# A change to a kernel

A Trainium2 kernel in Tile. Each change is traced through the code before it is run; then its result is given, and at the end why.

## The inputs

From the reference program:

~~~python
kernel_name = 'mk_gnn_resnorm_d4_gnn_r32_0a8a3d'
~~~

The reference program's inputs, by name, type and shape:

~~~text
x: float32 [3125, 256]
src: int32 [50000]
dst: int32 [50000]
edge_attr_10: float32 [50000, 10]
edge_attr_4: float32 [50000, 4]
L0_gnn_w_in: float32 [256, 256]
L0_gnn_b_in: float32 [256]
L0_gnn_ln1_g: float32 [2, 256]
L0_gnn_ln1_b: float32 [2, 256]
L0_gnn_ln2_g: float32 [2, 256]
L0_gnn_ln2_b: float32 [2, 256]
L0_gnn_wq: float32 [2, 256, 256]
L0_gnn_bq: float32 [2, 256]
L0_gnn_wk: float32 [2, 256, 256]
L0_gnn_bk: float32 [2, 256]
L0_gnn_wv: float32 [2, 256, 256]
L0_gnn_bv: float32 [2, 256]
L0_gnn_wo: float32 [2, 256, 256]
L0_gnn_bo: float32 [2, 256]
L0_gnn_w1: float32 [2, 256, 1024]
L0_gnn_b1: float32 [2, 1024]
L0_gnn_w2: float32 [2, 1024, 256]
L0_gnn_b2: float32 [2, 256]
L1_gnn_W: float32 [256, 64]
L1_gnn_Wl: float32 [4, 64]
L1_gnn_Wr: float32 [4, 64]
L1_gnn_b: float32 [64]
L2_gnn_W1: float32 [256, 256]
L2_gnn_b1: float32 [256]
L2_gnn_W2: float32 [256, 256]
L2_gnn_b2: float32 [256]
L2_gnn_a: float32 [1]
L3_gnn_w_00_0: float32 [64, 64]
L3_gnn_w_11_0: float32 [64, 64]
L3_gnn_w_01_1: float32 [64, 64]
L3_gnn_w_10_1: float32 [64, 64]
L3_gnn_fc_w1: float32 [10, 64]
L3_gnn_fc_w2: float32 [64, 1]
~~~

## The kernel

This version passes the check below. Parts that the changes do not touch are left out, as marked.

~~~python
import math
from contextlib import ExitStack
import concourse.bass as bass
import concourse.tile as tile
from concourse import mybir
from concourse.masks import make_identity
F32 = mybir.dt.float32
I32 = mybir.dt.int32
I16 = mybir.dt.int16
BF16 = mybir.dt.bfloat16
AF = mybir.ActivationFunctionType
ALU = mybir.AluOpType
AX = mybir.AxisListType
PSUM = bass.MemoryType.PSUM
DRAM = bass.MemoryType.DRAM
P = 128
D = 256
N = 3125
NN = 25
NP = NN * P
E = 50000
NT = 391
EP = NT * P
G = 5
NC = 16
TC = 25
CE = TC * P
H = 8
DH = D // H
FF = 1024
LAYERS = 2
H1, D1 = 4, 64
# ... lines 33 to 37 left out
NHI, NLO = NP // 64, 64
# ... lines 39 to 41 left out
CAP = S * P
SL = 8
W = 40
ER = 408
EL = ER * P
# ... lines 47 to 54 left out
RS = 1280
# ... lines 56 to 62 left out
class General:
    def __init__(self, ctx, tc, a, shared):
# ... lines 65 to 67 left out
        self.dram = ctx.enter_context(tc.tile_pool(name="dram", bufs=1, space=DRAM))
# ... lines 69 to 137 left out
    def sort(self, key_i, key_f, row_pool, tag):
# ... lines 139 to 141 left out
        with tc.tile_pool(name="so1", bufs=1) as cp:
# ... lines 143 to 148 left out
            ones = cp.tile([NHI, NLO], F32, name="ones")
# ... lines 150 to 189 left out
            before = cp.tile([P, NT], F32, name="before")
# ... lines 191 to 244 left out
    def order(self, table, width, span, tag):
        nc, k = self.nc, self.keep
        o = Order()
        o.rows = k.tile([P, NT, width], F32, name="rows_" + tag)
# ... lines 249 to 301 left out
    def edge_sums(self, o, table, width, load, mult, extra=None):
        nc, tc = self.nc, self.tc
        to = table[:EP, :].rearrange("(p j) f -> p j f", p=P)
        with tc.tile_pool(name="es", bufs=2) as sp, \
                tc.tile_pool(name="esk", bufs=2, space=PSUM) as pk, \
                tc.tile_pool(name="eso", bufs=3, space=PSUM) as po:
            for j0, n in GROUPS:
# ... lines 309 to 318 left out
                for i in range(n):
                    acc = po.tile([P, 512], F32, name="acc")
# ... lines 321 to 333 left out
    def node_sums(self, o, table, last, t, out, width, sbuf, psum):
# ... lines 335 to 339 left out
        acc = psum.tile([P, width], F32, name="carry")
# ... lines 341 to 344 left out
    def chunk_keys(self, o):
        nc, tc = self.nc, self.tc
        rows = self.dram.tile([NC * TC, P], F32, name="key_rows")
# ... lines 348 to 437 left out
    def qkv(self, l, h, s_self):
# ... lines 439 to 442 left out
        with tc.tile_pool(name="qkv1", bufs=1) as cp, tc.tile_pool(name="qkv", bufs=2) as sp, \
# ... lines 444 to 457 left out
            for t in range(NN):
# ... lines 459 to 476 left out
                scores = nc.vector.tensor_reduce(s_self[:, t, :], qk.rearrange("p (h d) -> p h d", d=DH),
                                                 AX.X, ALU.add)
        return (q_tab, k_tab, v_tab), scores
    def attention_block(self, l, h, s_self, tables, o, key_rows):
        nc, tc, a = self.nc, self.tc, self.a
        q_tab, k_tab, v_tab = tables
        scale = 1.0 / math.sqrt(DH)
        W = D + H
        sums = self.sums_table(f"att{l}", W + H, (W, -BIG))
        with ExitStack() as at:
            ep = at.enter_context(tc.tile_pool(name="att2", bufs=1))
# ... lines 488 to 528 left out
        with ExitStack() as at:
# ... lines 530 to 541 left out
            with tc.tile_pool(name="agg1", bufs=1) as gp, tc.tile_pool(name="agg", bufs=2) as sp, \
# ... lines 543 to 556 left out
                rz = gp.tile([P, NN, H], F32, name="rz")
# ... lines 558 to 622 left out
    def layer0(self, h, s_self, tables, o):
        nc, tc = self.nc, self.tc
        key_rows = self.chunk_keys(o)
        for l in range(LAYERS):
            if l:
                tables, _ = self.qkv(l, h, s_self)
# ... lines 629 to 642 left out
    def layer1(self, o):
        nc, tc, a = self.nc, self.tc, self.a
        W = D + H1
# ... lines 646 to 691 left out
        with tc.tile_pool(name="l1n1", bufs=1) as cp, tc.tile_pool(name="l1n", bufs=2) as sp, \
# ... lines 693 to 697 left out
            bf = b.rearrange("p h d -> p (h d)")
            mv = cp.tile([P, NN, 2], F32, name="mv_x")
            for t in range(NN):
                res = sp.tile([P, W], F32, name="res1")
                self.node_sums(o, sums, last, t, res, W, sp, pp)
                rz = sp.tile([P, H1], F32, name="rz1")
                nc.vector.tensor_scalar(rz, res[:, D:], 1e-12, None, op0=ALU.max)
                nc.vector.reciprocal(rz, rz)
                y = sp.tile([P, D], F32, name="y1")
# ... lines 707 to 710 left out
                neg = sp.tile([P, D], F32, name="neg")
# ... lines 712 to 732 left out
    def prelu(self, out, y, slope, sp):
        nc = self.nc
        neg = sp.tile([P, D], F32, name="neg2")
        nc.vector.tensor_scalar(neg, y, 0.0, slope, op0=ALU.min, op1=ALU.mult)
        nc.vector.scalar_tensor_tensor(out, y, 0.0, neg, op0=ALU.max, op1=ALU.add)
    def layer2(self, by_src, by_dst):
        nc, tc, a = self.nc, self.tc, self.a
        with tc.tile_pool(name="l2", bufs=1) as lp:
# ... lines 741 to 848 left out
    def run(self, out):
# ... lines 850 to 852 left out
        with tc.tile_pool(name="h", bufs=1) as hp:
            h = hp.tile([P, NN, D], F32, name="h")
            s_self = hp.tile([P, NN, H], F32, name="s_self")
            with tc.tile_pool(name="ed", bufs=1) as ep:
# ... lines 857 to 874 left out
                tables, scores = self.qkv(0, h, s_self)
# ... lines 876 to 898 left out
class Sorted(General):
# ... lines 900 to 946 left out
        for n, rows, dt in (("d", self.dst_rows, I16), ("s", self.src_rows, I32)):
# ... lines 948 to 952 left out
    def counts(self, k, cp, sp, raw):
# ... lines 954 to 965 left out
        nc.vector.scalar_tensor_tensor(code, d, float(NP), src, op0=ALU.mult, op1=ALU.add)
        more = cp.tile([P, NT], BF16, name="more")
        seen = cp.tile([P, NT], BF16, name="seen")
# ... lines 969 to 984 left out
        nc.vector.tensor_scalar(away, seen, 0.0, None, op0=ALU.is_gt)
        pad = cp.tile([P, NT], F32, name="pad")
        nc.vector.tensor_scalar(pad, d, float(NP), None, op0=ALU.is_ge)
        nc.vector.tensor_max(away, away, pad)
        behind = cp.tile([P, NT], F32, name="behind")
        nc.gpsimd.iota(behind, pattern=[[1, NT]], base=NP * NP, channel_multiplier=NT,
                       allow_small_or_imprecise_dtypes=True)
# ... lines 992 to 995 left out
    def clear(self, z, c):
        rows = self.mat[:NP * NP, :].rearrange("(p c) o -> p (c o)", p=P)
# ... lines 998 to 1000 left out
    def zeros(self):
        z = self.keep.tile([P, ZB], BF16, name="zmat")
        self.nc.vector.memset(z, 0.0)
        self.mat = self.dram.tile([NP * NP + EP, 1], BF16, name="mat")
        return z
    def fill(self, put, j, behind=None):
# ... lines 1007 to 1039 left out
    def load_qkv(self, l, cp):
# ... lines 1041 to 1055 left out
        def fold(pp):
            rows = cp.tile([P, D // P, P], F32, name="ln_rows")
# ... lines 1058 to 1067 left out
    def layernorm(self, sp, out, src, gain=None, bias=None):
        nc = self.nc
        mv = sp.tile([P, 2], F32, name="mv")
        self.stats(sp, src, mv)
        r = sp.tile([P, 1], F32, name="rstd")
        nc.scalar.activation(r, mv[:, 1:2], AF.Sqrt, bias=self.eps)
        nc.vector.reciprocal(r, r)
        nc.vector.tensor_scalar(out, src, mv[:, 0:1], r, op0=ALU.subtract, op1=ALU.mult)
        if gain is not None:
            nc.vector.tensor_mul(out, out, gain)
            nc.vector.tensor_add(out, out, bias)
# ... lines 1079 to 1087 left out
        nc.scalar.activation(out, src, AF.Identity, scale=r, bias=m)
# ... lines 1089 to 1115 left out
    def project_all(self, w, xs, wi, b, z, sp, ip, pp, mp, beside):
# ... lines 1117 to 1136 left out
        self.qkv_rows(w, NN - 1, last, sp, pp, mp)
        for t in range(NN - LATE, NN):
            self.edges_of(t)
    def scales(self, sp, mv, n):
        nc = self.nc
        r = sp.tile([P, GP], F32, name="rstd")
        nc.scalar.activation(r[:, :n], mv[:, :n, 1], AF.Sqrt, bias=self.eps)
        yield
        nc.vector.reciprocal(r[:, :n], r[:, :n])
# ... lines 1146 to 1148 left out
    def feed(self, hs, tiles, w, nxt, sp, hp, tp, mp):
        nc, n = self.nc, len(tiles)
        K = range(D // P)
        def turned(out, src):
            t = tp.tile([P, D // P, P], F32, name="xt_p")
            for k in K:
                nc.tensor.transpose(t[:, k, :], src[:, k * P:(k + 1) * P], self.ident)
            nc.scalar.copy(out, t)
# ... lines 1157 to 1159 left out
        r, m = yield from self.scales(sp, mv, n)
        xn = hp.tile([P, GP, D], F32, name="xn3")
        for i in range(n):
            nc.scalar.activation(xn[:, i, :], hs[:, i, :], AF.Identity, scale=r[:, i:i + 1], bias=m[:, i:i + 1])
        yield
        xt = hp.tile([P, D // P, GP, P], F32, name="xt2")
        for i in range(n):
            turned(xt[:, :, i, :], xn[:, i, :])
            yield
        hid = hp.tile([P, FF // P, GP * P], F32, name="hid")
        for f in range(FF // P):
            y_p = mp.tile([P, 2 * D], F32, name="mm")
# ... lines 1172 to 1174 left out
            nc.scalar.activation(hid[:, f, :n * P], y_p[:, :n * P], AF.Gelu, bias=w.b1[:, f:f + 1])
            yield
# ... lines 1177 to 1181 left out
        for i, u in enumerate(tiles):
            h = hs[:, i, :]
            nc.vector.tensor_add(h, h, w.b2)
            y_p = mp.tile([P, 2 * D], F32, name="mm")
            for f in range(FF // P):
                nc.tensor.matmul(y_p[:, :D], hid[:, f, i * P:(i + 1) * P], w.w2[:, f, :],
                                 start=(f == 0), stop=(f == FF // P - 1))
                if f == FF // P // 2 - 1:
                    yield
# ... lines 1191 to 1196 left out
            yield
        r, m = yield from self.scales(sp, mv, n)
        xn = hp.tile([P, GP, D], F32, name="xn3")
        for i, u in enumerate(tiles):
            nc.scalar.activation(xn[:, i, :], hs[:, i, :], AF.Identity, scale=r[:, i:i + 1], bias=m[:, i:i + 1])
            if nxt is None:
                nc.sync.dma_start(self.h[u * P:(u + 1) * P, :], xn[:, i, :])
        yield
        if nxt is None:
            l1 = self.l1
            for i, u in enumerate(tiles):
                xt = sp.tile([P, D // P, P], F32, name="xt")
                turned(xt, xn[:, i, :])
                yield
                y_p = mp.tile([P, 2 * D], F32, name="mm")
                for k in K:
                    nc.tensor.matmul(y_p[:, :D1 + 2 * H1], xt[:, k, :], l1.w[:, k, :], start=(k == 0), stop=(k == 1))
                yt_p = mp.tile([P, 2 * D], F32, name="mm")
# ... lines 1215 to 1219 left out
                nc.scalar.copy(yt, yt_p[:D1, :P])
                nc.sync.dma_start(l1.yt[:, u * P:(u + 1) * P], yt)
                yield
            return
        for i, u in enumerate(tiles):
            xt = sp.tile([P, D // P, P], F32, name="xt")
            turned(xt, xn[:, i, :])
            yield
            y = hp.tile([P, 3 * D], F32, name="qkv")
            for c0, c in ((0, 2 * D), (2 * D, D)):
                y_p = mp.tile([P, 2 * D], F32, name="mm")
# ... lines 1231 to 1233 left out
                if c0 == 0:
                    q = hp.tile([P, 3, D], BF16, name="q3")
                    nc.scalar.copy(q[:, 0, :], y[:, :D])
                yield
# ... lines 1238 to 1240 left out
            nc.scalar.copy(q[:, 1, :], rest)
# ... lines 1242 to 1246 left out
            yield
    def attend(self, l, qw):
        tc, a, plain = self.tc, self.a, self.nc
        nc = self.nc = InOrder(tc)
        scale = 1.0 / math.sqrt(DH)
        L, KV = D + H, 2 * D + H
        with ExitStack() as at:
            pool = lambda n, b, **k: at.enter_context(tc.tile_pool(name=n, bufs=b, **k))
            kp, op, ep, sp, hp = pool("kv", 7), pool("ohp", 3), pool("oht", 2), pool("sm", 2), pool("hidp", 1)
            qp, ap = pool("qe", 2, space=PSUM), pool("acc", 2, space=PSUM)
            ep2, tp = pool("te", 1, space=PSUM), pool("tp", 1, space=PSUM)
            mp = pool("mm", 2, space=PSUM)
            work, tiles, group, behind_all = [], {}, [], [None]
            def pump(n):
                while work and n:
                    try:
                        next(work[0])
                        n -= 1
                    except StopIteration:
                        work.pop(0)
            def fetch(t, i):
                if t < NN and i < len(self.parts_of(t)):
                    s0, n = self.parts_of(t)[i]
                    kv = kp.tile([P, PARTS[0][1], KV], F32, name="kv")
                    for s in range(n):
                        last = self.gather(kv[:, s, :2 * D], qw.kv, self.src[:, t, s0 + s:s0 + s + 1])
                    tiles[t].kv.append(kv)
                    behind_all[0] = last
                    return last
            def start(t):
# ... lines 1277 to 1282 left out
                s.keys = ep.tile([P, CAP], I16, name="keys", bufs=1)
# ... lines 1284 to 1288 left out
            def members(t):
# ... lines 1290 to 1292 left out
                s.oht = ep.tile([P, CAP], BF16, name="oht")[:, :s.n * P]
# ... lines 1294 to 1297 left out
            def scores(t):
                s = tiles[t]
                s.sc = sp.tile([P, S, H], F32, name="sc")[:, :s.n]
                for i, (h0, hn) in enumerate(self.parts_of(t)):
                    kv = s.kv[i]
                    for s0 in range(0, hn, 2):
                        n = min(2, hn - s0)
                        qe = qp.tile([P, 2, D], F32, name="qe")
                        for u in range(n):
                            for k in range(3):
                                nc.tensor.matmul(qe[:, u, :], s.slots[:, h0 + s0 + u, :], s.q[:, k, :],
                                                 start=(k == 0), stop=(k == 2))
                        nc.vector.tensor_mul(kv[:, s0:s0 + n, :D], kv[:, s0:s0 + n, :D], qe[:, :n, :])
                    nc.vector.tensor_reduce(s.sc[:, h0:h0 + hn, :],
                                            kv[:, :hn, :D].rearrange("p s (h d) -> p s h d", d=DH),
                                            AX.X, ALU.add)
                    if l == 0 and i == 0:
                        before = ep2.tile([P, S, 3 * H], F32, name="te")
                        nc.tensor.matmul(before[:, 0, :1], self.lower, self.deg[:, t:t + 1], start=True, stop=True)
                    if l == 0 and i == 1:
                        nc.vector.tensor_copy(self.row[:, t:t + 1], before[:, 0, :1])
                    pump(1)
                edges = self.scores[t % 2]
                nc.sync.dma_start(edges[:s.n * P, :].rearrange("(p s) h -> p s h", s=s.n), s.sc)
                behind = fetch(t + 1, 0) or behind_all[0]
                for c in range(FILLED[l] + t * FILL[l], FILLED[l] + (t + 1) * FILL[l]):
                    self.fill(self.put0[:, c:c + 1], c, behind)
                s.mine = sp.tile([P, W, H], F32, name="mine")
                behind_all[0] = nc.gpsimd.indirect_dma_start(
                    out=s.mine.rearrange("p w h -> p (w h)"), out_offset=None, in_=edges,
                    in_offset=bass.IndirectOffsetOnAxis(ap=self.row[:, t:t + 1], axis=0))
                s.vt = sp.tile([P, D], F32, name="vt")
                nc.sync.dma_start(s.vt, qw.kv[t * P:(t + 1) * P, D:])
            def maxima(t):
# ... lines 1332 to 1335 left out
                nc.vector.tensor_add(s.mine, s.mine, pen[:, :, None].to_broadcast([P, W, H]))
# ... lines 1337 to 1351 left out
                nc.scalar.activation(s.cs, s.cs, AF.Exp, scale=scale)
            def weights(t):
# ... lines 1354 to 1358 left out
                for i, (h0, hn) in enumerate(self.parts_of(t)):
                    nc.scalar.activation(s.kv[i][:, :hn, 2 * D:], s.sc[:, h0:h0 + hn, :], AF.Exp, scale=scale)
                for i, (h0, hn) in enumerate(self.parts_of(t)):
                    oh = op.tile([P, PARTS[0][1], P], F32, name="oh")
                    nc.vector.tensor_tensor(oh[:, :hn], self.iota[:, None, :].to_broadcast([P, hn, P]),
                                            self.key[:, t, h0:h0 + hn, None].to_broadcast([P, hn, P]),
                                            op=ALU.is_equal)
                    s.oh.append(oh)
            def values(t, i):
# ... lines 1368 to 1370 left out
                h0, hn = self.parts_of(t)[i]
                kv = s.kv[i]
                if i == 0:
                    s.acc = ap.tile([P, L], F32, name="acc")
                v = kv[:, :hn, D:2 * D].rearrange("p s (h d) -> p s h d", d=DH)
                nc.vector.tensor_mul(v, v, kv[:, :hn, 2 * D:, None].to_broadcast([P, hn, H, DH]))
                for u in range(hn):
                    nc.tensor.matmul(s.acc, s.oh[i][:, u, :], kv[:, u, D:], start=(h0 + u == 0), stop=(h0 + u == s.n - 1))
                fetch(t + 2, i + 1) if i + 1 < len(PARTS) else None
            def normal(t):
                s = tiles[t]
                rz = sp.tile([P, H], F32, name="rz")
                nc.vector.tensor_add(rz, s.cs, s.acc[:, D:])
                nc.vector.reciprocal(rz, rz)
                has = sp.tile([P, 1], F32, name="has")
                nc.vector.tensor_scalar(has, self.deg[:, t:t + 1], 0.0, None, op0=ALU.is_gt)
                nc.vector.tensor_scalar(rz, rz, has, None, op0=ALU.mult)
                head = [P, H, DH]
                vh = s.vt.rearrange("p (h d) -> p h d", d=DH)
                nc.vector.tensor_add(s.vt, s.vt, s.acc[:, :D])
                nc.vector.tensor_mul(vh, vh, rz[:, :, None].to_broadcast(head))
            def project(t):
                s = tiles[t]
                y_p = mp.tile([P, 2 * D], F32, name="mm")
# ... lines 1395 to 1397 left out
            def put(t, y_p):
                s = tiles.pop(t)
                nc.vector.tensor_add(s.h, s.h, w.bo)
                nc.vector.tensor_add(s.h, s.h, y_p[:, :D])
                group.append(t)
                if len(group) == GP or t >= NN - 3:
                    work.append(self.feed(s.hs[:, t % GP + 1 - len(group):], list(group), w, nxt, sp, hp, tp, mp))
                    if t < NN - 2:
                        work.extend(self.radial(sp, mp) for _ in range(2 if t < GP else 1))
# ... lines 1407 to 1415 left out
            for t in range(NN + 2):
# ... lines 1417 to 1424 left out
                if t < NN:
                    scores(t)
                    if t == 0:
                        fetch(1, 1)
                        fetch(1, 2)
                        w.fold(mp)
                    if t == 1:
                        nxt.fold(mp) if nxt else self.l1.fold(mp, tp)
                if 0 <= p < NN:
                    maxima(p)
                if 0 <= pp < NN:
# ... lines 1436 to 1440 left out
                    for k in range(D // P):
                        nc.tensor.transpose(t_p[:, k, :], s.vt[:, k * P:(k + 1) * P], self.ident)
                    nc.scalar.copy(s.at, t_p)
# ... lines 1444 to 1455 left out
                if 0 <= p < NN:
                    s = tiles[p]
                    vh = s.vt.rearrange("p (h d) -> p h d", d=DH)
                    nc.vector.tensor_mul(vh, vh, s.cs[:, :, None].to_broadcast([P, H, DH]))
# ... lines 1460 to 1463 left out
    def load_l1(self):
# ... lines 1465 to 1472 left out
        def fold(mp, tp):
            t = tp.tile([P, D // P, P], F32, name="xt_p")
            for k in range(D // P):
                nc.tensor.transpose(t[:D1, k, :], l1.w[:, k, :D1], self.ident)
            wt = wp.tile([D1, D // P, P], F32, name="l1_wt")
            nc.vector.tensor_copy(wt, t[:D1])
            p = mp.tile([P, 2 * D], F32, name="mm")
# ... lines 1480 to 1483 left out
    def layer0(self, qw):
        nc = self.nc
        self.scores = []
        z = self.wp.tile([P, H], F32, name="zs")
        nc.vector.memset(z, 0.0)
        for i in range(2):
            t = self.dram.tile([CAP + P, H], F32, name=f"scores{i}")
            nc.sync.dma_start(t[CAP:, :], z)
            self.scores.append(t)
# ... lines 1493 to 1495 left out
    def split(self, sp, parts, src, name="rest"):
        nc = self.nc
        nc.scalar.copy(parts[:, 0, :], src)
        r = sp.tile([P, parts.shape[-1]], F32, name=name)
        nc.vector.tensor_sub(r, src, parts[:, 0, :])
        nc.scalar.copy(parts[:, 1, :], r)
        nc.vector.tensor_sub(parts[:, 2, :], r, parts[:, 1, :])
    def layer1(self, parts):
        nc, tc, a = self.nc, self.tc, self.a
        A1 = D1 + 1
        mat = self.mat[:NP * NP, :].rearrange("(d s) o -> d (s o)", s=NP)
        with ExitStack() as at:
            pool = lambda n, b, **k: at.enter_context(tc.tile_pool(name=n, bufs=b, **k))
            cp = pool("l1c", 1)
            xe = cp.tile([P, NN, H1, A1], F32, name="xe")
            fe = cp.tile([P, NN, 2 * H1], F32, name="fe")
            b = cp.tile([P, H1, D1], F32, name="l1_b")
            vec = a["L1_gnn_b"]
            nc.sync.dma_start(b, bass.AP(tensor=vec.tensor, offset=vec.offset, ap=[[0, P], [0, H1], [1, D1]]))
            bf = b.rearrange("p h d -> p (h d)")
            l1 = self.l1
            er, xa = l1.er, l1.xa
            yt = cp.tile([D1, NP], F32, name="yt_s")
            for c in range(0, NP, 5 * P):
                nc.sync.dma_start(yt[:, c:c + 5 * P], l1.yt[:, c:c + 5 * P])
            wlb = cp.tile([D1, H1, P], F32, name="l1_wlb")
            nc.vector.tensor_copy(wlb, l1.wr[:, H1:, None].to_broadcast([D1, H1, P]))
            ones = cp.tile([P, 1], F32, name="l1_one")
            nc.vector.memset(ones, -1.0)
            top = cp.tile([P, 2 * H1], F32, name="l1_top")
            nc.vector.tensor_reduce(top, er.rearrange("p t h -> p h t"), AX.X, ALU.max)
            half = cp.tile([2 * H1, H1], F32, name="l1_half")
            nc.vector.tensor_sub(half, self.ident[:2 * H1, H1:2 * H1], self.ident[:2 * H1, :H1])
            nc.vector.tensor_scalar(half, half, 0.4, None, op0=ALU.mult)
            fr, mid = cp.tile([P, NN, H1], F32, name="fr"), cp.tile([P, H1], F32, name="l1_mid")
            with tc.tile_pool(name="l1f", bufs=1, space=PSUM) as fp:
                top_p = fp.tile([2 * H1, P], F32, name="top_p")
                nc.tensor.transpose(top_p, top, self.ident)
                most = cp.tile([2 * H1, 1], F32, name="l1_most")
                nc.vector.tensor_reduce(most, top_p, AX.X, ALU.max)
                rows = cp.tile([2 * H1, P], F32, name="l1_rows")
                nc.vector.tensor_copy(rows, most.to_broadcast([2 * H1, P]))
                mid_p = fp.tile([P, H1], F32, name="mid_p")
                nc.tensor.matmul(mid_p, rows, half, start=True, stop=True)
                nc.vector.tensor_copy(mid, mid_p)
            low = cp.tile([P, H1], F32, name="l1_low")
            nc.vector.tensor_scalar(low, mid, -1.0, None, op0=ALU.mult)
            for h in range(H1):
                nc.scalar.activation(fr[:, :, h], er[:, :, h], AF.Exp, scale=0.8, bias=mid[:, h:h + 1])
            nc.scalar.activation(fe, er, AF.Exp, scale=0.2)
            for h in range(H1):
                nc.vector.tensor_mul(xe[:, :, h, :], xa, fe[:, :, h:h + 1].to_broadcast([P, NN, A1]))
            lp, ep, mp, op, sp = pool("l1l", 2), pool("l1e", 4), pool("l1m", 4), pool("l1o", 1), pool("l1n", 2)
            ap, pp = pool("l1a", 1, space=PSUM), pool("l1t", 2, space=PSUM)
            def scores(s0, h0):
                el = lp.tile([P, 2, RS], F32, name="el")
                for h in range(2):
                    for c in range(s0, min(s0 + RS, NP), 512):
                        n = min(512, s0 + RS - c, NP - c)
                        e_p = pp.tile([P, 512], F32, name="r_p")
                        nc.tensor.matmul(e_p[:, :n], wlb[:, h0 + h, :], yt[:, c:c + n], start=True, stop=True)
# ... lines 1557 to 1600 stand in the diff
                        nc.tensor.transpose(r_p[:, h, :], ot[:, h, u * P - s0:(u + 1) * P - s0],
                                            self.ident[:A1, :A1])
                    rz = sp.tile([P, H1], F32, name="rz1")
                    own = fe[:, u, H1:]
                    nc.vector.tensor_mul(rz, r_p[:, :, D1], own)
                    nc.vector.tensor_scalar(rz, rz, 1e-12, None, op0=ALU.max)
                    nc.vector.reciprocal(rz, rz)
                    nc.vector.tensor_mul(rz, rz, own)
                    y = sp.tile([P, D], F32, name="y1")
                    nc.vector.tensor_mul(y.rearrange("p (h d) -> p h d", d=D1), r_p[:, :, :D1],
                                         rz[:, :, None].to_broadcast([P, H1, D1]))
                    nc.vector.tensor_add(y, y, bf)
                    neg = sp.tile([P, D], F32, name="neg")
                    nc.vector.tensor_scalar(neg, y, 0.0, None, op0=ALU.min)
                    nc.scalar.activation(neg, neg, AF.Exp)
                    nc.vector.scalar_tensor_tensor(y, y, 0.0, neg, op0=ALU.max, op1=ALU.add)
                    x = self.x[:, u, :]
# ... lines 1618 to 1623 stand in the diff
        mat = self.mat[:NP * NP, :].rearrange("(d s) o -> d (s o)", s=NP)
        n = CT * P
        chunks = [(c * CT, CT) for c in range(NN // CT)]
        if last:
            alone = mp.tile([P, CT, n], BF16, name="m2t", bufs=3).rearrange("p c (x o) -> p (c x) o", o=P)
            nc.sync.dma_start(alone, mat[:, NP - P:].rearrange("(b p) o -> p b o", p=P))
            chunks[-1:] = [(NN - CT, CT - 1), (NN - 1, 1)]
# ... lines 1631 to 1656 stand in the diff
        nc, tc, a = self.nc, self.tc, self.a
        with ExitStack() as at:
            pool = lambda n, b, **k: at.enter_context(tc.tile_pool(name=n, bufs=b, **k))
            cp, mp, sp = pool("l2c", 1), pool("l2m", 8), pool("l2s", 2)
            ap, pp = pool("l2a", 1, space=PSUM), pool("l2p", 1, space=PSUM)
            slope = self.bcast(cp, a["L2_gnn_a"], 1, "slope")
            ws = [self.weight(cp, a[f"L2_gnn_W{n}"], f"l2_W{n}") for n in (1, 2)]
            bs = [self.bcast(cp, a[f"L2_gnn_b{n}"], D, f"l2_b{n}") for n in (1, 2)]
            mids = cp.tile([P, NN, 3, D], BF16, name="mids")
            num = cp.tile([P, NN, 5], F32, name="num2")
            out_inv = cp.tile([P, NN], F32, name="out_inv")
            def summed(acc, scale):
                y = sp.tile([P, D], F32, name="y2")
                nc.scalar.activation(y, acc[:, :D], AF.Copy, scale=scale)
                nc.vector.scalar_tensor_tensor(y, acc[:, D:], scale, y, op0=ALU.mult, op1=ALU.add)
                return y
            def tally(m, b, c):
                junk = sp.tile([P, 5 * P], BF16, name="junk2")
                nc.scalar.activation(junk, m, AF.Copy, accum_out=num[:, b, c:c + 1])
            for n in (0, 1):
                def to_dst(t, acc):
                    y = summed(acc, self.inv[:, t:t + 1])
                    yt = self.transposed(pp, sp, y, "yt2")
                    w_p = pp.tile([P, D], F32, name="w_p")
                    for k in range(D // P):
                        nc.tensor.matmul(w_p, yt[:, k, :], ws[n][:, k, :], start=(k == 0), stop=(k == 1))
                    self.split(sp, mids[:, t], w_p)
                def to_src(t, acc):
                    y = summed(acc, out_inv[:, t:t + 1])
                    nc.vector.tensor_add(y, y, bs[n])
                    if n == 0:
                        self.prelu(y, y, slope, sp)
                        self.split(sp, parts[:, t], y)
                        return
                    x = self.x[:, t, :]
                    nc.vector.tensor_add(y, y, x)
                    self.prelu(y, y, slope, sp)
                    nc.vector.tensor_add(y, y, x)
                    self.layernorm(sp, x, y)
                    self.l3_row(tab, t, sp)
                self.conv(True, parts, mp, ap, None if n else tally, to_dst)
                if n == 0:
# ... lines 1699 to 1702 left out
                    nc.vector.reciprocal(out_inv, out_inv)
                    nc.vector.tensor_mul(out_inv, out_inv, has)
                self.conv(False, mids, mp, ap, None, to_src, last=(n == 1))
    def load_edge_weights(self, cp):
# ... lines 1707 to 1715 left out
        ew.next = 0
        self.rows = self.dram.tile([EL, 4], F32, name="e_w4")
        self.ew = ew
    def radial(self, sp, mp):
        nc, a, ew, F = self.nc, self.a, self.ew, 64
        b0 = ew.next
        ew.next = b1 = min(b0 + RB, EB)
        if b0 == b1:
# ... lines 1724 to 1727 left out
        for u in range(RU):
            n = min(b1 - b0, NT - u * EB - b0)
            if n > 0:
                nc.sync.dma_start(emb[10 * u:10 * (u + 1), :n, :].rearrange("k b e -> k (b e)"),
                                  a["edge_attr_10"][:, (u * EB + b0) * P:(u * EB + b0 + n) * P])
        yield
        for b in range(b0, b1):
            p = mp.tile([P, 2 * D], F32, name="mm")
            nc.tensor.matmul(p[:, :RU * F], emb[:, b - b0, :], ew.w1.rearrange("k u f -> k (u f)"),
                             start=True, stop=True)
            hs = sp.tile([P, RU, F], F32, name="rad_h")
            nc.scalar.activation(hs.rearrange("p u f -> p (u f)"), p[:, :RU * F], AF.Silu,
                                 scale=1.0 / math.sqrt(10.0))
            nc.vector.tensor_mul(hs, hs, ew.w2[:, None, :].to_broadcast([P, RU, F]))
            nc.vector.tensor_reduce(ew.rad[:, :, b], hs, AX.X, ALU.add)
        yield
    def edge_weights(self, cp, pp):
        nc, a, rows = self.nc, self.a, self.rows
        assert self.ew.next == EB
        z = cp.tile([P, P, 4], F32, name="w4", bufs=1)
        nc.vector.memset(z[:ER - NT], 0.0)
        nc.sync.dma_start(rows[EP:, :].rearrange("(r p) i -> r p i", p=P), z[:ER - NT])
        rad = self.ew.rad.rearrange("p u b -> p (u b)")
        for c in range(LCH):
            n = min(P, NT - c * P)
            attr = cp.tile([P, P, 4], F32, name="attr")
            nc.sync.dma_start(attr[:, :n], a["edge_attr_4"][:, c * P:c * P + n, :])
            nc.vector.tensor_mul(attr[:, :n], attr[:, :n], rad[:, c * P:c * P + n, None].to_broadcast([P, n, 4]))
            tp = pp.tile([P, 2 * D], F32, name="r_p")
            tp = tp.rearrange("p (i e) -> p i e", i=4)
            for i in range(4):
                nc.tensor.transpose(tp[:n, i, :], attr[:, :n, i], self.ident)
            o = cp.tile([P, P, 4], F32, name="w4", bufs=1)
            nc.scalar.copy(o[:n].rearrange("r p i -> r i p"), tp[:n])
            nc.sync.dma_start(rows[c * P * P:(c * P + n) * P, :].rearrange("(r p) i -> r p i", p=P), o[:n])
            yield
    def l3_row(self, tab, t, sp):
# ... lines 1765 to 1767 left out
        nc.scalar.copy(y[:, M:].rearrange("p (m o) -> p o m", m=3),
                       self.x[:, t, M:].rearrange("p (o m) -> p o m", m=3))
        nc.sync.dma_start(tab[t * P:(t + 1) * P, :], y)
    def layer3(self, tab, out):
# ... lines 1772 to 1774 left out
        with ExitStack() as at:
# ... lines 1776 to 1779 left out
            for t in range(NN):
                n = self.wide(t)
                nc.sync.dma_start(w4[:, t, :n],
                                  self.rows[bass.ds(self.at[t], n * P), :].rearrange("(p s) k -> p s k", s=n))
# ... lines 1784 to 1796 left out
            for t in range(NN):
# ... lines 1798 to 1803 left out
                for s in range(last + 1):
                    ws = sp.tile([P, 4, P], F32, name="ws")
                    nc.vector.tensor_tensor(ws, oh[:, s, None, :].to_broadcast([P, 4, P]),
                                            w4[:, t, s, :, None].to_broadcast([P, 4, P]), op=ALU.mult)
# ... lines 1808 to 1813 left out
                nc.scalar.copy(sums[:, :2, :].rearrange("p a b -> p (a b)"), acc0)
                nc.scalar.copy(sums[:, 2:, :], acc1.rearrange("p m b c -> p m (b c)"))
                tp = pp.tile([P, 5, P], F32, name="tp3")
                for i in range(5):
                    nc.tensor.transpose(tp[:, i, :], sums[:, i, :], self.ident)
                st = sp.tile([P, 5, P], F32, name="st3")
                nc.scalar.copy(st, tp)
# ... lines 1821 to 1829 left out
                self.layernorm(sp, y, x)
                n = min(P, N - t * P)
                nc.sync.dma_start(out[t * P:t * P + n, :], y[:n, :])
    def prepare(self, rows, test):
        nc, tc = self.nc, self.tc
        self.h = self.dram.tile([NP, D], F32, name="h")
        with ExitStack() as at:
# ... lines 1837 to 1841 left out
            rows()
            for n in ("src_rows", "dst_rows", "e_src", "e_dst"):
                setattr(self, n, getattr(self.sh, n))
            ip, pp, mp = pool("ina", 1, space=PSUM), pool("inp", 2, space=PSUM), pool("inm", 2, space=PSUM)
            self.qw = self.load_qkv(0, cp)
            self.qw.fold(mp)
# ... lines 1848 to 1852 left out
            beside = self.counts(cp, pool("cn", 1), pool("cn2", 2), raw)
            self.project_all(self.qw, *pw, self.z, sp, ip, pp, mp, beside)
            for _ in beside:
                pass
# ... lines 1857 to 1860 left out
    def run(self, ctx, out):
# ... lines 1862 to 1874 left out
        self.l1.yt = self.dram.tile([D1, NP], F32, name="yt_d")
# ... lines 1876 to 1880 left out
        nc.vector.reciprocal(self.inv, self.inv)
        nc.vector.tensor_mul(self.inv, self.inv, has)
        tab = self.dram.tile([NP, D], F32, name="l3_tab")
        with tc.tile_pool(name="xp", bufs=1) as xp:
            self.x = xp.tile([P, NN, D], F32, name="x")
            with tc.tile_pool(name="parts", bufs=1) as pp:
                parts = pp.tile([P, NN, 3, D], BF16, name="parts")
                self.layer1(parts)
                self.layer2(parts, tab)
# ... lines 1890 to 1893 left out
    def tile(self, shape, dtype, name):
        return (self.mm if name == "mm" else self.small).tile(shape, dtype, name=name)
class Gnn:
    def __init__(self, ctx, tc, a):
# ... lines 1898 to 1901 left out
        self.dram = ctx.enter_context(tc.tile_pool(name="edram", bufs=1, space=DRAM))
        self.k = k
        sh.ident = k.tile([P, P], F32, name="ident")
        make_identity(nc, sh.ident)
# ... lines 1906 to 1913 left out
    def edge_rows(self):
# ... lines 1915 to 1918 left out
        with tc.tile_pool(name="er", bufs=1) as cp, tc.tile_pool(name="erp", bufs=1, space=PSUM) as pp:
            for n, rows, to, dt, fill in (("src", sh.src_rows, sh.e_src, I32, 0),
# ... lines 1921 to 1928 left out
                for c in range(LCH):
                    m = min(P, NT - c * P)
                    nc.tensor.transpose(tp[:m, c, :], kf[:, c * P:c * P + m], sh.ident)
# ... lines 1932 to 1944 left out
                nc.sync.dma_start(rows[:FRONT].rearrange("(r e) -> r e", r=1), front)
    def test(self, pp):
# ... lines 1947 to 1949 left out
        with tc.tile_pool(name="te", bufs=1) as cp:
# ... lines 1951 to 1957 left out
            _, nxt = shifted(1)
            _, far = shifted(W)
            ci, _ = shifted(CAP)
# ... lines 1961 to 1968 left out
            nc.vector.tensor_scalar(real, d, float(NP), None, op0=ALU.is_lt)
# ... lines 1970 to 1973 left out
            for n, v in (("td", di), ("tc", ci)):
# ... lines 1975 to 1977 left out
                tiles.append(i)
# ... lines 1979 to 1981 left out
            ones = cp.tile([P, 1], F32, name="ones1")
            nc.vector.memset(ones, 1.0)
            tot = pp.tile([P, 4, P], F32, name="rad_p")[:1, 0, :NN + 3]
            nc.tensor.matmul(tot, ones, num, start=True, stop=True)
# ... lines 1986 to 2006 left out
def _laid_out(inputs):
    import numpy as np
    arrays = {}
    for name, v in inputs.items():
        v = np.asarray(v)
        if name in ("src", "dst"):
            v = np.concatenate([v, np.full(EP - E, NP - 1, v.dtype)]).reshape(NT, P).T
        elif name == "edge_attr_4":
            v = np.concatenate([v, np.zeros((EP - E, 4), v.dtype)]).reshape(NT, P, 4).transpose(1, 0, 2)
        elif name == "edge_attr_10":
            v = np.concatenate([v, np.zeros((EP - E, 10), v.dtype)]).T
        elif name == "x":
            v = np.concatenate([v, np.zeros((NP - N, D), v.dtype)])
        elif name in ("L1_gnn_Wl", "L1_gnn_Wr"):
# ... lines 2021 to 2023 left out
def kernel(**inputs):
# ... lines 2025 to 2031 left out
    out = nc.dram_tensor("out", (N, D), F32, kind="ExternalOutput").ap()
# ... lines 2033 to 2035 left out
~~~

## The check

Each version is built for the chip and then run in the instruction-level simulator with its race detector on. The run must end, and the outputs must be finite and agree with the reference within bounds. A version can fail by a data race, a semaphore race, a deadlock, NaN or inf, wrong values, a read of memory that it has not written, or a refusal by the build. The simulator fills memory that was never written with NaN and refuses most reads of bytes that still belong to an earlier tile. Tile gives a tile its slot at its first write; tiles of one tag take their slots in the order in which the code first writes them, while other ready work may be reordered; a deadlock over slots is found when the kernel is built. The race detector takes semaphore waits and drains, with what follows from them, as order. Queue order serves between TensorE's matmuls and transposes, except in the row-tile case below; on another engine it does not order a compute instruction's write after an earlier compute instruction's read, whatever the distance. It also counts as data races, when nothing orders them, two engines on one PSUM bank and 32-partition quadrant, reads included; two matmuls from different row tiles of one tiling mode into one bank and quadrant; and two Pool instructions in which different Q7 cores both read or both write the same 16 partitions, the cores being counted from each operand's start partition. A wait on an engine's compute instruction covers its earlier compute instructions. Most reads of SBUF or PSUM bytes last written under another tensor's name are refused, padding included.

## Change 1, to the kernel above

~~~diff
--- before.py
+++ after.py
@@ -1557,44 +1557,7 @@
                         nc.scalar.activation(el[:, h, c - s0:c - s0 + n], e_p[:, :n], AF.Exp, scale=0.8,
                                              bias=low[:, h0 + h:h0 + h + 1])
                 return el
-            blocks = [(s0, h0) for s0 in range(0, NP, RS) for h0 in range(0, H1, 2)]
-            els = [scores(*blocks[0])]
-            for s0 in range(0, NP, RS):
-                R = min(RS, N - s0)
-                ot = op.tile([A1, H1, RS], F32, name="ot")
-                if R < min(RS, NP - s0):
-                    nc.vector.memset(ot[:, :, R:NP - s0], 1.0)
-                for h0 in range(0, H1, 2):
-                    accs = {}
-                    for h in (h0, h0 + 1):
-                        for c in range(0, R, 512):
-                            acc = ap.tile([A1, 512], F32, name=f"acc{h - h0}_{c}")
-                            accs[h, c] = acc
-                    el = els.pop()
-                    beside = self.edge_weights(sp, pp) if (s0, h0) == blocks[1] else iter(())
-                    for t in range(NN):
-                        if t == NN // 2 and (s0, h0) != blocks[-1]:
-                            els.append(scores(*blocks[blocks.index((s0, h0)) + 1]))
-                        if t % 5 == 2:
-                            next(beside, None)
-                        if s0 == h0 == 0:
-                            nc.sync.dma_start(self.x[:, t, :], self.h[t * P:(t + 1) * P, :])
-                        m = mp.tile([P, RS], BF16, name="m1")
-                        nc.sync.dma_start(m[:, :R], mat[t * P:(t + 1) * P, s0:s0 + R])
-                        for h in (h0, h0 + 1):
-                            e = ep.tile([P, RS], F32, name="e")
-                            nc.scalar.activation(e[:, :R], el[:, h - h0, :R], AF.Relu, scale=fr[:, t, h:h + 1],
-                                                 bias=ones)
-                            nc.vector.scalar_tensor_tensor(e[:, :R], e[:, :R], 1.0, m[:, :R],
-                                                           op0=ALU.add, op1=ALU.mult)
-                            for c in range(0, R, 512):
-                                n = min(512, R - c)
-                                nc.tensor.matmul(accs[h, c][:, :n], xe[:, t, h, :], e[:, c:c + n],
-                                                 start=(t == 0), stop=(t == NN - 1))
-                    for h in (h0, h0 + 1):
-                        for c in range(0, R, 512):
-                            n = min(512, R - c)
-                            nc.scalar.copy(ot[:, h, c:c + n], accs[h, c][:, :n])
+            def finished(s0, ot):
                 for u in range(s0 // P, min(s0 + RS, NP) // P):
                     r_p = pp.tile([P, 512], F32, name="r_p")[:, :H1 * A1].rearrange("p (h d) -> p h d", h=H1)
                     for h in range(H1):
@@ -1618,6 +1581,54 @@
                     nc.vector.scalar_tensor_tensor(y, y, -1.0, x, op0=ALU.add, op1=ALU.add)
                     self.layernorm(sp, x, y)
                     self.split(sp, parts[:, u], x)
+                    yield
+            behind = iter(())
+            blocks = [(s0, h0) for s0 in range(0, NP, RS) for h0 in range(0, H1, 2)]
+            els = [scores(*blocks[0])]
+            for s0 in range(0, NP, RS):
+                R = min(RS, N - s0)
+                for h0 in range(0, H1, 2):
+                    accs = {}
+                    for h in (h0, h0 + 1):
+                        for c in range(0, R, 512):
+                            acc = ap.tile([A1, 512], F32, name=f"acc{h - h0}_{c}")
+                            accs[h, c] = acc
+                    el = els.pop()
+                    beside = self.edge_weights(sp, pp) if (s0, h0) == blocks[1] else iter(())
+                    for t in range(NN):
+                        if t == NN // 2 and (s0, h0) != blocks[-1]:
+                            els.append(scores(*blocks[blocks.index((s0, h0)) + 1]))
+                        if t % 5 == 2:
+                            next(beside, None)
+                        if t % 2 == 1:
+                            next(behind, None)
+                        if s0 == h0 == 0:
+                            nc.sync.dma_start(self.x[:, t, :], self.h[t * P:(t + 1) * P, :])
+                        m = mp.tile([P, RS], BF16, name="m1")
+                        nc.sync.dma_start(m[:, :R], mat[t * P:(t + 1) * P, s0:s0 + R])
+                        for h in (h0, h0 + 1):
+                            e = ep.tile([P, RS], F32, name="e")
+                            nc.scalar.activation(e[:, :R], el[:, h - h0, :R], AF.Relu, scale=fr[:, t, h:h + 1],
+                                                 bias=ones)
+                            nc.vector.scalar_tensor_tensor(e[:, :R], e[:, :R], 1.0, m[:, :R],
+                                                           op0=ALU.add, op1=ALU.mult)
+                            for c in range(0, R, 512):
+                                n = min(512, R - c)
+                                nc.tensor.matmul(accs[h, c][:, :n], xe[:, t, h, :], e[:, c:c + n],
+                                                 start=(t == 0), stop=(t == NN - 1))
+                    for _ in behind:
+                        pass
+                    if h0 == 0:
+                        ot = op.tile([A1, H1, RS], F32, name="ot")
+                        if R < min(RS, NP - s0):
+                            nc.vector.memset(ot[:, :, R:NP - s0], 1.0)
+                    for h in (h0, h0 + 1):
+                        for c in range(0, R, 512):
+                            n = min(512, R - c)
+                            nc.scalar.copy(ot[:, h, c:c + n], accs[h, c][:, :n])
+                behind = finished(s0, ot)
+            for _ in behind:
+                pass
     def conv(self, turned, parts, mp, ap, seen, done, last=False):
         nc = self.nc
         CT = 5
@@ -1631,26 +1642,30 @@
         for c, (t0, many) in enumerate(chunks):
             accs = []
             for i in range(many):
-                acc = ap.tile([P, 2 * D], F32, name=f"cv{i}")
+                acc = ap.tile([P, 2 * D], F32, name="cv", bufs=6)
                 accs.append(acc)
-            for b in range(NN):
+            for b0 in range(0, NN, CT):
+                rows = range(b0, b0 + CT)
                 if last and t0 == NN - 1:
-                    m = alone[:, b, :]
-                elif not turned:
-                    m = mp.tile([P, n], BF16, name="m2")
-                    nc.sync.dma_start(m[:, :many * P], mat[b * P:(b + 1) * P, t0 * P:(t0 + many) * P])
+                    ms = {b: alone[:, b, :] for b in rows}
+                elif turned:
+                    mt = mp.tile([P, CT, n], BF16, name="m2t", bufs=3)
+                    nc.sync.dma_start_transpose(mt, mat[c * n:(c + 1) * n, b0 * P:b0 * P + n])
+                    ms = {b: mt[:, b - b0, :] for b in rows}
                 else:
-                    if b % CT == 0:
-                        mt = mp.tile([P, CT, n], BF16, name="m2t", bufs=3)
-                        nc.sync.dma_start_transpose(mt, mat[c * n:(c + 1) * n, b * P:b * P + n])
-                    m = mt[:, b % CT, :]
+                    ms = {}
+                    for b in rows:
+                        ms[b] = m = mp.tile([P, n], BF16, name="m2", bufs=12)
+                        nc.sync.dma_start(m[:, :many * P], mat[b * P:(b + 1) * P, t0 * P:(t0 + many) * P])
                 if seen is not None:
-                    seen(m, b, c)
+                    for b in rows:
+                        seen(ms[b], b, c)
                 for i in range(many):
-                    block = m[:, i * P:(i + 1) * P]
-                    nc.tensor.matmul(accs[i], block, parts[:, b, :2, :].rearrange("p a f -> p (a f)"),
-                                     start=(b == 0), stop=False)
-                    nc.tensor.matmul(accs[i][:, :D], block, parts[:, b, 2, :], start=False, stop=(b == NN - 1))
+                    for b in rows:
+                        block = ms[b][:, i * P:(i + 1) * P]
+                        nc.tensor.matmul(accs[i], block, parts[:, b, :2, :].rearrange("p a f -> p (a f)"),
+                                         start=(b == 0), stop=False)
+                        nc.tensor.matmul(accs[i][:, :D], block, parts[:, b, 2, :], start=False, stop=(b == NN - 1))
             for i in range(many):
                 done(t0 + i, accs[i])
     def layer2(self, parts, tab):
~~~

### Trace

1. The diff, in order.
 - layer1, first hunk: the block loop moves below; the per-tile ending becomes a generator `finished(s0, ot)`. It touches PSUM tag `r_p`, `sp` tags, `self.x` and `parts`.
 - layer1, second hunk: `yield` per tile, `behind` stepped at odd `t`, drained before `ot` (pool `l1o`, one slot) is first written; the memset of `ot` moves after the matmuls.
 - conv: five PSUM tags `cv0`..`cv4` become one tag `cv` with 6 slots.
 - conv: `b` is walked in groups of 5 with `i` outside `b`; `m2` goes from 8 slots to 12; `m2t` keeps 3.

2. Generator contents and bindings. `finished` takes `s0` and `ot` as parameters, so later rebinding of either in the outer loop does not reach it. It is called at the end of each `s0`, after both `h0` passes, so all four heads of `ot` have been copied when the body first runs. The rest (`fe`, `bf`, `pp`, `sp`, `parts`) are enclosing names that are not rebound in the printed lines. `h` and `u` are local to the generator.

3. Trip counts. `s0` takes 0, 1280, 2560. For 0 and 1280 the generator has 10 tiles; for 2560, (3200−2560)/128 = 5. In block (1280, 0) `t % 2 == 1` holds for t = 1, 3, …, 23, twelve steps, so all 10 tiles of s0 = 0 are emitted, and `for _ in behind` finds nothing left. In (1280, 2) the generator is spent and `next(behind, None)` does nothing. In (2560, 0) tiles 10 to 19 go the same way. After the last block the drain emits tiles 20 to 24, inside the ExitStack. Every `parts[:, u]` for u = 0..24 is therefore written before `layer2` reads it.

4. Does the single `ot` slot lock up or get overwritten early? The new `ot` is made at `if h0 == 0:` after `for _ in behind: pass`. Its first write, the memset or `nc.scalar.copy(ot[:, h, c:c + n], ...)`, is traced after the old tile's last transposes. The old tile's release depends on those transposes, which need only `r_p` and `ident`; none depends on the new `ot`. The chain ends.

5. The ragged block. For s0 = 2560, R = min(1280, 565) = 565 and NP − s0 = 640. The memset covers columns 565..639 for all heads; the copies write 0..511 and 512..564. The transposes read columns up to 639. All were written under this `ot`, as they were with the old placement.

6. PSUM in layer1. Six `acc{h}_{c}` tags at one slot plus `r_p` at two make 8 banks, as before. Could a generator hold an `r_p` across a yield while `scores` asks for more? `finished` takes `r_p`, transposes four heads into it, reads it through VectorE and yields only after `split`. `edge_weights` likewise reads `tp` by `nc.scalar.copy` before its yield. `scores` drains each `e_p` by an Exp. No bank is held over a yield by a later consumer. The open accumulators are in other banks, so a transpose's clearing of has-written bits, which the Trainium skill's PSUM page limits to the 2 KiB bank and the quadrants written, does not reach them.

7. Inputs moved relative to their loads. `self.x[:, t, :]` is loaded during block (0, 0); the first `finished` step is in (1280, 0). `edge_weights` starts at blocks[1] = (0, 2) and is stepped at t = 2, 7, 12, 17, 22; with 391 columns in chunks of 128 that is four chunks, so five steps finish it. The `sp` tags shared by the two generators are then used in sequence, and Tile orders slot reuse in any case.

8. conv, PSUM count. Each `cv` is [P, 512] fp32 = 2 KiB, one bank; six slots give 6. In `l2p`, bufs = 1, stand `w_p` (1 KiB, padded to a bank) and the tile made in `transposed`, whose body is left out; one such tile makes 8 in all. Layer1 already uses 8 banks under the same outer scope, so no outer pool holds a bank. The printed lines put the total at the limit, not past it.

9. conv slots by hand. Chunk 0 takes slots 0..4. In chunk 1 acc 5 takes slot 5; acc 6 needs slot 0, free once `done(0, ...)` has run `summed`, which reads both halves. `done` for chunk 0 is traced before any matmul of chunk 1 and needs only `yt2`, `w_p` and `sp`. No cycle arises. The last call has chunks of 5, 5, 5, 5, 4, 1, which take slots in the same way.

10. Accumulation with `i` outside `b`. For acc i at b0 = 0: b = 0 has `start`, 512 columns; then `[:, :D]` adds with start False; b = 1..4 add. At b0 = 5 acc i resumes with start False. Another acc's start clears bits only in its own bank. The last trip b = 24 carries stop. Each element sums the same terms in the same order as before.

11. Block tiles. Not turned: five `m2` tiles per group, all kept until i = many−1; twelve slots hold two groups and two more. First writes go in order of b, and no group needs more than five at once. For (20, 4) columns 0..511 are loaded and blocks 0..3 read exactly those. For (24, 1) `alone[:, b, :]` is [P, 128] from a [P, 25, 128] view, i = 0 only. Turned: the transpose uses `b0`, the same value as the former `b` at b % 5 == 0, and `mt[:, b - b0, :]` is the former `mt[:, b % CT, :]`. `alone` holds one `m2t` slot with no later `m2t` user in that call.

12. `seen` runs only for `turned` with n = 0, reading fully written [P, 640] views into `junk2` and `num[:, b, c]`, with c = 0..4. The order among the five is by tile dependencies.

13. SBUF. `m2` grows by 4 × 1280 = 5120 bytes. Layer2's own large tiles are `mids` 38400, `m2` 15360, `m2t` 19200 and weights of about 6 KiB, with small scratch. Layer1 under the same outer tiles holds `xe` 26000, `yt_s` 12800, `el` 20480, `e` 20480, `m1` 10240, `ot` 20480 and more, which is larger. Layer1 fits, so layer2 has room.

14. Weighing. No step found an unordered access, an unwritten read or a slot cycle. The riskiest new access is the write of the next `ot` into its single slot while the previous block's ending is delayed; `for _ in behind: pass` ahead of the allocation closes it. The bank total of exactly 8 in layer2 is the remaining doubt, through the unprinted `transposed`. The forecast is that this version runs and agrees.

Verdict before the run: it passes the check (chance of passing: 90 in 100).

### Result

The version passed the check. It also gave the right result on a Trainium2 chip.

## Why change 1 passed

A near version read memory that it had not written, or went out of bounds:

~~~text
RuntimeError: Attempt to read data for sbuf tensor parts_18430 (id: 2079) accessed memory that's potentially conflicting with
  - wqkv_2331 (line 1042, 
~~~

From that version to this one:

~~~diff
--- before.py
+++ after.py
@@ -1559,29 +1559,28 @@
                 return el
             def finished(s0, ot):
-                pass
-            for u in range(s0 // P, min(s0 + RS, NP) // P):
-                r_p = pp.tile([P, 512], F32, name="r_p")[:, :H1 * A1].rearrange("p (h d) -> p h d", h=H1)
-                for h in range(H1):
-                    nc.tensor.transpose(r_p[:, h, :], ot[:, h, u * P - s0:(u + 1) * P - s0],
-                                        self.ident[:A1, :A1])
-                rz = sp.tile([P, H1], F32, name="rz1")
-                own = fe[:, u, H1:]
-                nc.vector.tensor_mul(rz, r_p[:, :, D1], own)
-                nc.vector.tensor_scalar(rz, rz, 1e-12, None, op0=ALU.max)
-                nc.vector.reciprocal(rz, rz)
-                nc.vector.tensor_mul(rz, rz, own)
-                y = sp.tile([P, D], F32, name="y1")
-                nc.vector.tensor_mul(y.rearrange("p (h d) -> p h d", d=D1), r_p[:, :, :D1],
-                                     rz[:, :, None].to_broadcast([P, H1, D1]))
-                nc.vector.tensor_add(y, y, bf)
-                neg = sp.tile([P, D], F32, name="neg")
-                nc.vector.tensor_scalar(neg, y, 0.0, None, op0=ALU.min)
-                nc.scalar.activation(neg, neg, AF.Exp)
-                nc.vector.scalar_tensor_tensor(y, y, 0.0, neg, op0=ALU.max, op1=ALU.add)
-                x = self.x[:, u, :]
-                nc.vector.scalar_tensor_tensor(y, y, -1.0, x, op0=ALU.add, op1=ALU.add)
-                self.layernorm(sp, x, y)
-                self.split(sp, parts[:, u], x)
-                yield
+                for u in range(s0 // P, min(s0 + RS, NP) // P):
+                    r_p = pp.tile([P, 512], F32, name="r_p")[:, :H1 * A1].rearrange("p (h d) -> p h d", h=H1)
+                    for h in range(H1):
+                        nc.tensor.transpose(r_p[:, h, :], ot[:, h, u * P - s0:(u + 1) * P - s0],
+                                            self.ident[:A1, :A1])
+                    rz = sp.tile([P, H1], F32, name="rz1")
+                    own = fe[:, u, H1:]
+                    nc.vector.tensor_mul(rz, r_p[:, :, D1], own)
+                    nc.vector.tensor_scalar(rz, rz, 1e-12, None, op0=ALU.max)
+                    nc.vector.reciprocal(rz, rz)
+                    nc.vector.tensor_mul(rz, rz, own)
+                    y = sp.tile([P, D], F32, name="y1")
+                    nc.vector.tensor_mul(y.rearrange("p (h d) -> p h d", d=D1), r_p[:, :, :D1],
+                                         rz[:, :, None].to_broadcast([P, H1, D1]))
+                    nc.vector.tensor_add(y, y, bf)
+                    neg = sp.tile([P, D], F32, name="neg")
+                    nc.vector.tensor_scalar(neg, y, 0.0, None, op0=ALU.min)
+                    nc.scalar.activation(neg, neg, AF.Exp)
+                    nc.vector.scalar_tensor_tensor(y, y, 0.0, neg, op0=ALU.max, op1=ALU.add)
+                    x = self.x[:, u, :]
+                    nc.vector.scalar_tensor_tensor(y, y, -1.0, x, op0=ALU.add, op1=ALU.add)
+                    self.layernorm(sp, x, y)
+                    self.split(sp, parts[:, u], x)
+                    yield
             behind = iter(())
             blocks = [(s0, h0) for s0 in range(0, NP, RS) for h0 in range(0, H1, 2)]
~~~

The change could most easily have broken at where the per-tile loop and its `yield` stand. In the passing version both lie inside `def finished(s0, ot):`, so of these two functions only `finished` is a generator. `layer1` stays a plain function that `self.layer1(parts)` runs at once. `behind = finished(s0, ot)` is stepped by `next(behind, None)` and emptied by `for _ in behind`, in the blocks and again after the last one, so `self.split(sp, parts[:, u], x)` is emitted for all 25 tiles before `self.layer2(parts, tab)`.

In the near version `finished` is only `pass`, and the loop with its `yield` stands in `layer1`'s own body. By Python's rule that makes `layer1` a generator function: `self.layer1(parts)` builds an object that nothing iterates, and no line of the body runs. `parts` is never written before `layer2` reads it. `layer2` then reads it, and the message refuses that read of `parts_18430` because the bytes conflict with the earlier tile `wqkv_2331`. The unbound `s0` and `ot` of the moved loop never come into play. The deciding rule comes from Python and the code. The refusal of bytes that belong to an earlier tile comes from the check and the message.

The trace in hindsight. Step 3 decided it: its counts of 10, 10 and 5 tiles and the two drains hold. No step says why the `yield` must stay inside `finished`.

Step 4: "need only `r_p` and `ident`" is false; the transposes also read the old `ot`.

Step 7: "The `sp` tags shared by the two generators" is false for the printed lines: `edge_weights` uses `attr` and `w4`, `finished` `rz1`, `y1`, `neg` and, through `layernorm` and `split`, `mv`, `rstd`, `rest`; what they share is the PSUM tag `r_p`.

Step 9: "needs only `yt2`, `w_p` and `sp`" is false: `to_dst` also reads `ws` and writes `mids`, and `to_src` uses neither `yt2` nor `w_p`.

Step 8 rested on the left-out body of `transposed`; the pass settles that the banks fit.

To carry over. When a block with a `yield` is moved into a nested generator, check which `def` encloses the `yield`, and that every generator made is emptied before its output is read.
